# A change to a kernel

A Trainium2 kernel in Tile for eight cores. Each change is traced through the code before it is run; then its result is given, and at the end why.

## The inputs

From the reference program:

~~~python
kernel_name = 'mk_prb_d1_jaxref_r4_de97dd'
_drawn_inputs = setup_float32
def setup_float32(seed: int=0):
    np.random.seed(seed)
    _w = jnp.asarray
    def _L0_attn_setup():
        import jax, jax.numpy as jnp
        import numpy as np
        D_IN = 256
        D_OUT = 256
        key = jax.random.key(0)
        kx, kq, kk, kv = jax.random.split(key, 4)
        B, S = (4, 512)
        scale = 1.0 / np.sqrt(D_IN)
        return {'x': jax.random.normal(kx, (B, S, D_IN), dtype=jnp.float32), 'Wq': jax.random.normal(kq, (D_IN, D_OUT), dtype=jnp.float32) * scale, 'Wk': jax.random.normal(kk, (D_IN, D_OUT), dtype=jnp.float32) * scale, 'Wv': jax.random.normal(kv, (D_IN, D_OUT), dtype=jnp.float32) * scale}
    _L0_attn_in = _L0_attn_setup()
    def _L0_ffn_setup():
        import jax, jax.numpy as jnp
        import numpy as np
        DMODEL = 256
        N_EXPERTS = 16
        EXPERT_SIZE = 64
        K = 4
        key = jax.random.key(0)
        k1, k2, k3, k4 = jax.random.split(key, 4)
        std_sel = 1.0 / np.sqrt(DMODEL)
        std_val = 1.0 / np.sqrt(N_EXPERTS * EXPERT_SIZE)
        return {'x': jax.random.normal(k1, (4, 512, DMODEL), dtype=jnp.float32), 'expert_sel': jax.random.normal(k2, (N_EXPERTS, DMODEL), dtype=jnp.float32) * std_sel, 'keys': jax.random.normal(k3, (N_EXPERTS, DMODEL, EXPERT_SIZE), dtype=jnp.float32) * std_sel, 'values': jax.random.normal(k4, (N_EXPERTS, EXPERT_SIZE, DMODEL), dtype=jnp.float32) * std_val, 'route_scale': jnp.ones((1,), dtype=jnp.float32)}
    _L0_ffn_in = _L0_ffn_setup()
    _d = {'L0_attn_x': _L0_attn_in['x'], 'L0_attn_Wq': _L0_attn_in['Wq'], 'L0_attn_Wk': _L0_attn_in['Wk'], 'L0_attn_Wv': _L0_attn_in['Wv'], 'L0_ffn_expert_sel': _L0_ffn_in['expert_sel'], 'L0_ffn_keys': _L0_ffn_in['keys'], 'L0_ffn_values': _L0_ffn_in['values'], 'L0_ffn_route_scale': _L0_ffn_in['route_scale']}
    _x0 = _d['L0_attn_x']
    _d['L0_attn_x'] = jax.random.normal(jax.random.fold_in(jax.random.key(0), 1), (16, 1024, 256), dtype=_x0.dtype)
    del _x0
    return _d
def setup_float32(seed=0):
    import zlib
    import numpy as np
    out = dict(_drawn_inputs(seed))
    spreads = {}
    factors = {}
    for name, (base, spread) in spreads.items():
        noise = np.random.default_rng([zlib.crc32(name.encode()), seed]).standard_normal(out[name].shape)
        drawn = base * np.exp(spread * noise) if base else spread * noise
        out[name] = jnp.asarray(drawn.astype(out[name].dtype))
    for name, factor in factors.items():
        out[name] = (out[name] * factor).astype(out[name].dtype)
    return out
def setup_inputs():
    return {k: jnp.asarray(v).astype(jnp.bfloat16) for k, v in setup_float32(0).items()}
~~~

## The kernel

This version passes the check below.

~~~python
import concourse.bass as bass
import concourse.tile as tile
from concourse import mybir
from concourse.libnrt import (
    PhysicalAddress,
    get_dma_mask_from_physical,
    logical_to_physical_core_id,
)
from concourse.masks import make_identity
BF = mybir.dt.bfloat16
F32 = mybir.dt.float32
I32 = mybir.dt.int32
ACT = mybir.ActivationFunctionType
OP = mybir.AluOpType
AX = mybir.AxisListType
ET = mybir.EngineType
P = 128
D = 256
S = 1024
NB = 2
NT = 16
NE = 16
EPS = 1e-5
SCALE = 1.0 / 16.0
SIGMA8_LIMIT = 4.2**8
CHUNKS = ((0, 4), (4, 4), (8, 4), (12, 2), (14, 1), (15, 1))
def input_shard_spec():
    return {"L0_attn_x": (("core_a", "core_b", "hbm"), None, None)}
def kernel(tc, ins, outs):
    nc = tc.nc
    x_in = ins["L0_attn_x"]
    out = outs[0]
    with (
        tc.sbuf_pool(name="recv", bufs=1) as rp,
        tc.sbuf_pool(name="const", bufs=1) as cp,
        tc.sbuf_pool(name="main", bufs=1) as mp,
        tc.sbuf_pool(name="work", bufs=2) as wp,
        tc.tile_pool(name="dram", bufs=1, space=bass.MemoryType.DRAM) as dp,
        tc.psum_pool(name="ps", bufs=1) as pp,
    ):
        recv = [
            rp.tile([P, 7, nt, D], BF, name=f"recv{c}")
            for c, (_, nt) in enumerate(CHUNKS)
        ]
        ychunk = [
            rp.tile([P, nt, D], BF, name=f"y{c}") for c, (_, nt) in enumerate(CHUNKS)
        ]
        with tc.collective(
            replica_groups=[list(range(8))],
            shared_outs=[r[:] for r in recv],
            sems=len(CHUNKS),
        ) as cc:
            body(tc, nc, ins, x_in, out, cp, mp, wp, dp, pp, recv, ychunk, cc)
def body(tc, nc, ins, x_in, out, cp, mp, wp, dp, pp, recv, ychunk, cc):
    def bank(tag, bufs, shape=(P, 512), dtype=F32, name=None):
        return pp.tile(list(shape), dtype, tag=tag, bufs=bufs, name=name or f"ps_{tag}")
    wq = cp.tile([P, 2, D], BF, name="wq")
    wk = cp.tile([P, 2, D], BF, name="wk")
    wv = cp.tile([P, 2, D], BF, name="wv")
    xs = mp.tile([P, NT, D], BF, name="xs")
    ksb = cp.tile([P, 2, NE, 64], BF, name="ksb")
    vsb = cp.tile([P, 8, D], BF, name="vsb")
    sel = cp.tile([NE, D], BF, name="sel")
    rsc = cp.tile([P, 1], BF, name="rsc")
    xr = x_in.rearrange("b (t p) d -> p (b t) d", p=P)
    nc.scalar.dma_start(out=wq[:], in_=ins["L0_attn_Wq"].rearrange("(k p) e -> p k e", p=P))
    nc.sync.dma_start(out=xs[:, 0:4, :], in_=xr[:, 0:4, :])
    nc.scalar.dma_start(out=wk[:], in_=ins["L0_attn_Wk"].rearrange("(k p) e -> p k e", p=P))
    nc.sync.dma_start(out=xs[:, 4:8, :], in_=xr[:, 4:8, :])
    nc.scalar.dma_start(out=sel[:], in_=ins["L0_ffn_expert_sel"][:, :])
    nc.scalar.dma_start(out=wv[:], in_=ins["L0_attn_Wv"].rearrange("(k p) e -> p k e", p=P))
    nc.sync.dma_start(out=xs[:, 8:12, :], in_=xr[:, 8:12, :])
    nc.sync.dma_start(out=xs[:, 12:16, :], in_=xr[:, 12:16, :])
    keys = ins["L0_ffn_keys"]
    for k in range(2):
        nc.sync.dma_start(
            out=ksb[:, k, :, :],
            in_=keys[:, k * P : (k + 1) * P, :].rearrange("e p h -> p e h"),
        )
    nc.sync.dma_start(
        out=vsb[:],
        in_=ins["L0_ffn_values"].rearrange("e h d -> (e h) d").rearrange("(k p) d -> p k d", p=P),
    )
    nc.sync.dma_start(out=rsc[:], in_=ins["L0_ffn_route_scale"][:].partition_broadcast(P))
    ident = cp.tile([P, P], BF, name="ident")
    make_identity(nc, ident[:])
    tri = cp.tile([P, P], BF, name="tri")
    nc.gpsimd.memset(tri[:], 1.0)
    nc.gpsimd.affine_select(
        out=tri[:], in_=tri[:], compare_op=OP.is_ge, fill=0.0, base=0,
        pattern=[[1, P]], channel_multiplier=-1,
    )
    negm = cp.tile([P, P], F32, name="negm")
    nc.gpsimd.memset(negm[:], 0.0)
    nc.gpsimd.affine_select(
        out=negm[:], in_=negm[:], compare_op=OP.is_ge, fill=-3.0e38, base=0,
        pattern=[[-1, P]], channel_multiplier=1,
    )
    epst = cp.tile([P, 1], F32, name="epst")
    nc.vector.memset(epst[:], EPS)
    ones = cp.tile([P, 1], F32, name="ones")
    nc.vector.memset(ones[:], 1.0)
    vaug = mp.tile([P, NT, 258], BF, name="vaug")
    nc.gpsimd.memset(vaug[:, :, 256:257], 1.0)
    wt = []
    for nm, w in (("q", wq), ("k", wk)):
        pt = bank("h", 2, (P, 2, D), BF, name=f"pt{nm}")
        for e in range(2):
            for k in range(2):
                nc.tensor.transpose(pt[:, e, k * P : (k + 1) * P], w[:, k, e * P : (e + 1) * P], ident[:])
        t = cp.tile([P, 2, D], BF, name=f"w{nm}T")
        nc.vector.tensor_copy(t[:], pt[:])
        wt.append(t)
    wqT, wkT = wt
    pa = bank("s", 3, (P, 2, D), name="pa")
    for k in range(2):
        for e in range(2):
            nc.tensor.matmul(pa[:, k, :], wqT[:, e, k * P : (k + 1) * P], wkT[:, e, :], start=e == 0, stop=e == 1)
    a_bf = cp.tile([P, 2, D], BF, name="a_bf")
    nc.scalar.copy(a_bf[:], pa[:])
    ac = cp.tile([P, 2, D], BF, name="ac")
    acol = cp.tile([P, 2], F32, name="acol")
    nc.vector.tensor_copy(acol[:], pa[:, :, 128])
    for k in range(2):
        nc.vector.tensor_scalar(ac[:, k, :], pa[:, k, :], acol[:, k : k + 1], None, OP.subtract)
    pselT = bank("h", 2, (P, 2, NE), BF, name="pselT")
    for k in range(2):
        nc.tensor.transpose(pselT[:, k, :], sel[:, k * P : (k + 1) * P], ident[:NE, :NE])
    selT = cp.tile([P, 2, NE], BF, name="selT")
    nc.vector.tensor_copy(selT[:], pselT[:])
    prev = a_bf
    for rnd in range(2):
        pb = bank("s", 3, (P, 2, D), name=f"pb{rnd}")
        for m in range(2):
            for k in range(2):
                nc.tensor.matmul(pb[:, m, :], prev[:, k, m * P : (m + 1) * P], prev[:, k, :], start=k == 0, stop=k == 1)
        if rnd == 0:
            prev = cp.tile([P, 2, D], BF, name="gram")
            nc.scalar.copy(prev[:], pb[:])
    junk = cp.tile([P, 2, D], BF, name="junk")
    ssq = cp.tile([P, 1], F32, name="ssq")
    nc.scalar.activation(junk[:], pb[:], ACT.Square, accum_out=ssq[:])
    pf = bank("f", 1, (P, 512), name="pf")
    nc.tensor.matmul(pf[0:1, 0:1], ssq[:], ones[:], start=True, stop=True)
    okf = cp.tile([1, 1], I32, name="okf")
    nc.vector.tensor_scalar(okf[:], pf[0:1, 0:1], SIGMA8_LIMIT, None, OP.is_le)
    xnT = mp.tile([P, 2, NT * P], BF, name="xnT")
    xk1 = mp.tile([P, NT * P], BF, name="xk1")
    zT = mp.tile([P, 2, NT * P], BF, name="zT")
    mv = mp.tile([P, NT, 2], F32, name="mv")
    rstd = mp.tile([P, NT], F32, name="rstd")
    nmr = mp.tile([P, NT], F32, name="nmr")
    lgp = None
    pr = []
    for g in range(4):
        t0 = 4 * g
        st = wp.tile([P, 4, 6], F32, name="st", tag="st")
        for i in range(4):
            nc.vector.bn_stats(st[:, i, :], xs[:, t0 + i, :])
            nc.vector.bn_aggr(mv[:, t0 + i, :], st[:, i, :])
        lnv = wp.tile([P, 4], F32, name="lnv", tag="lnv")
        nc.scalar.activation(lnv[:], mv[:, t0 : t0 + 4, 1], ACT.Ln, bias=epst[:])
        nc.scalar.activation(rstd[:, t0 : t0 + 4], lnv[:], ACT.Exp, scale=-0.5)
        nc.vector.scalar_tensor_tensor(
            nmr[:, t0 : t0 + 4], mv[:, t0 : t0 + 4, 0], -1.0, rstd[:, t0 : t0 + 4], OP.mult, OP.mult
        )
        xn = wp.tile([P, 4, D], BF, name="xn", tag="xn")
        for i in range(4):
            t = t0 + i
            eng = nc.vector if (g == 0 or i % 2 == 0) else nc.gpsimd
            eng.tensor_scalar(xn[:, i, :], xs[:, t, :], rstd[:, t : t + 1], nmr[:, t : t + 1], OP.mult, OP.add)
        pt = bank("h", 2, (P, 2, 512), BF, name="ptx")
        for i in range(4):
            for k in range(2):
                nc.tensor.transpose(pt[:, k, i * P : (i + 1) * P], xn[:, i, k * P : (k + 1) * P], ident[:])
        q0, q1 = t0 * P, (t0 + 4) * P
        nc.vector.tensor_copy(xnT[:, :, q0:q1], pt[:])
        nc.gpsimd.tensor_copy(xk1[:, q0:q1], xnT[:, 1, q0:q1])
        nc.gpsimd.memset(xk1[0:1, q0:q1], 1.0)
        for m in range(2):
            pz = bank("s", 3, name="pz")
            for k in range(2):
                nc.tensor.matmul(pz[:], ac[:, k, m * P : (m + 1) * P], xnT[:, k, q0:q1], start=k == 0, stop=k == 1)
            nc.scalar.copy(zT[:, m, q0:q1], pz[:])
        if g % 2 == 0:
            lgp = bank("o", 1, (P, 8, NE), name="lgp")
        for j in range(2):
            pv = bank("s", 3, (P, 2, D), name="pv")
            for i in range(2):
                t = t0 + 2 * j + i
                for k in range(2):
                    xT = xnT[:, k, t * P : (t + 1) * P]
                    nc.tensor.matmul(pv[:, i, :], xT, wv[:, k, :], start=k == 0, stop=k == 1)
                    nc.tensor.matmul(lgp[:, t % 8, :], xT, selT[:, k, :], start=k == 0, stop=k == 1)
            t = t0 + 2 * j
            nc.scalar.copy(vaug[:, t : t + 2, 0:D], pv[:])
        if g % 2 == 1:
            e = wp.tile([P, 8, NE], F32, name="sige", tag="sige")
            nc.scalar.activation(e[:], lgp[:], ACT.Exp, scale=-1.0)
            pr.append(e)
    gb = []
    gsb = mp.tile([P, 8, NT * P], BF, name="gsb")
    for b in range(NB):
        e = pr[b]
        p1 = wp.tile([P, 8, NE], F32, name="p1", tag="p1")
        nc.vector.tensor_scalar(p1[:], e[:], 1.0, None, OP.add)
        prob = wp.tile([P, 8, NE], F32, name="prob", tag="prob")
        nc.vector.reciprocal(prob[:], p1[:])
        top = wp.tile([P, 8, 8], F32, name="top", tag="top")
        rest = wp.tile([P, 8, NE], F32, name="rest", tag="rest")
        for t in range(8):
            nc.vector.max(top[:, t, :], prob[:, t, :])
        ssum = wp.tile([P, 8], F32, name="ssum", tag="ssum")
        nc.vector.tensor_reduce(ssum[:], top[:, :, 0:4], AX.X, OP.add)
        nc.vector.memset(top[:, :, 4:8], -1.0)
        for t in range(8):
            nc.vector.match_replace(rest[:, t, :], top[:, t, :], prob[:, t, :], 0.0)
        nc.vector.tensor_scalar(ssum[:], ssum[:], 1e-9, None, OP.max)
        rs = wp.tile([P, 8], F32, name="rs", tag="rs")
        nc.vector.reciprocal(rs[:], ssum[:])
        nc.vector.tensor_scalar(rs[:], rs[:], rsc[:], None, OP.mult)
        nc.vector.tensor_tensor(prob[:], prob[:], rest[:], OP.subtract)
        gt = wp.tile([P, NE, 8], BF, name="gt", tag="gt")
        nc.vector.tensor_tensor(
            gt[:].rearrange("p e t -> p t e"), prob[:], rs[:].unsqueeze(2).to_broadcast([P, 8, NE]), OP.mult
        )
        pg = bank("f", 1, (P, P), BF, name="pg")
        nc.tensor.transpose(pg[:], gt[:].rearrange("p e t -> p (e t)"), ident[:])
        gT = wp.tile([P, P], BF, name="gT", tag="gT")
        nc.vector.tensor_copy(gT[:], pg[:])
        gd = dp.tile([P, P], BF, name=f"gd{b}")
        nc.sync.dma_start(out=gd[:], in_=gT[:])
        gv = gd[:].rearrange("(r o t) q -> o r (t q)", o=2, t=8)
        for h in range(2):
            for o in range(2):
                nc.sync.dma_start(
                    out=gsb[64 * o : 64 * o + 64, :, b * S + h * 512 : b * S + h * 512 + 512],
                    in_=gv[o, :, h * 512 : h * 512 + 512].partition_broadcast(64),
                )
    okv = nc.values_load(okf[:], engines=[ET.PE, ET.DVE, ET.SP], min_val=0, max_val=1)
    md = dp.tile([NT, P], BF, name="md")
    with tc.If(okv == 0):
        mx = mp.tile([P, NT], F32, name="mx")
        mx2 = mp.tile([P, NT, 2], F32, name="mx2")
        for t in range(NT):
            b, i = divmod(t, 8)
            ncols = (i + 1) * P
            for c in range(2):
                w = min(512, ncols - c * 512)
                if w <= 0:
                    continue
                ps = bank("s", 3, name="psm")
                for k in range(2):
                    nc.tensor.matmul(
                        ps[:, 0:w], zT[:, k, t * P : (t + 1) * P],
                        xnT[:, k, b * S + c * 512 : b * S + c * 512 + w], start=k == 0, stop=k == 1,
                    )
                if c * 512 + w == ncols:
                    nc.vector.tensor_tensor(ps[:, w - P : w], ps[:, w - P : w], negm[:], OP.add)
                nc.vector.tensor_reduce(mx2[:, t, c : c + 1], ps[:, 0:w], AX.X, OP.max)
            if i >= 4:
                nc.vector.tensor_tensor(mx[:, t : t + 1], mx2[:, t, 0:1], mx2[:, t, 1:2], OP.max)
            else:
                nc.vector.tensor_copy(mx[:, t : t + 1], mx2[:, t, 0:1])
        mneg = mp.tile([P, NT], BF, name="mneg")
        nc.vector.tensor_scalar(mneg[:], mx[:], -1.0, None, OP.mult)
        pm = bank("f", 1, (NT, P), BF, name="pm")
        nc.tensor.transpose(pm[:], mneg[:], ident[:])
        mT = mp.tile([NT, P], BF, name="mT")
        nc.vector.tensor_copy(mT[:], pm[:])
        nc.sync.dma_start(out=md[:], in_=mT[:])
        nc.sync.dma_start(out=zT[0:1, 1, :], in_=md[:].rearrange("t q -> (t q)").unsqueeze(0))
    state = {}
    def scores(g, j):
        b, hf = divmod(g, 2)
        pt = state[g]["pt"]
        lo = max(hf * 512, j * P)
        w = hf * 512 + 512 - lo
        ps = bank("s", 3, name="psc")
        q0 = b * S + lo
        k0 = b * S + j * P
        nc.tensor.matmul(ps[:, 0:w], xnT[:, 0, k0 : k0 + P], zT[:, 0, q0 : q0 + w], start=True, stop=False)
        nc.tensor.matmul(ps[:, 0:w], xk1[:, k0 : k0 + P], zT[:, 1, q0 : q0 + w], start=False, stop=True)
        off = lo - hf * 512
        nc.scalar.activation(pt[:, j, off : off + w], ps[:, 0:w], ACT.Exp, scale=SCALE)
        if j * P >= hf * 512:
            nc.gpsimd.affine_select(
                out=pt[:, j, off : off + P], in_=pt[:, j, off : off + P], compare_op=OP.is_ge, fill=0.0,
                base=0, pattern=[[1, P]], channel_multiplier=-1,
            )
    def ffn1(g, m):
        gh = state[g]["gh"]
        ph = bank("h", 2, name="ph")
        for k in range(2):
            nc.tensor.matmul(
                ph[:], ksb[:, k, 2 * m : 2 * m + 2, :].rearrange("p e h -> p (e h)"),
                xnT[:, k, g * 512 : g * 512 + 512], start=k == 0, stop=k == 1,
            )
        nc.vector.scalar_tensor_tensor(
            gh[:, m, :], ph[:], 0.0, gsb[:, m, g * 512 : g * 512 + 512], OP.max, OP.mult
        )
    def pv_part(g, i):
        b, hf = divmod(g, 2)
        pt = state[g]["pt"]
        t = 4 * g + i
        n = 4 * hf + i + 1
        po = bank("o", 1, (P, 257), name="po")
        for j in range(n):
            nc.tensor.matmul(
                po[:], pt[:, j, i * P : (i + 1) * P], vaug[:, b * 8 + j, 0:257], start=j == 0, stop=j == n - 1
            )
        rl = wp.tile([P, 1], F32, name="rl", tag="rl")
        nc.vector.reciprocal(rl[:], po[:, 256:257])
        t1 = wp.tile([P, D], F32, name="t1", tag="t1")
        nc.vector.scalar_tensor_tensor(t1[:], po[:, 0:D], rl[:], xs[:, t, :], OP.mult, OP.add)
        state[g][f"t1{i}"] = t1
    def ffn2(g, i):
        gh = state[g]["gh"]
        t = 4 * g + i
        pf = bank("f", 1, (P, D), name="pff")
        for m in range(8):
            nc.tensor.matmul(pf[:], gh[:, m, i * P : (i + 1) * P], vsb[:, m, :], start=m == 0, stop=m == 7)
        c = next(n for n, (a, k) in enumerate(CHUNKS) if a <= t < a + k)
        a, nt = CHUNKS[c]
        nc.vector.tensor_tensor(ychunk[c][:, t - a, :], state[g][f"t1{i}"][:], pf[:], OP.add)
        if t == a + nt - 1:
            ship(c)
    outv = out.rearrange("(r b) s d -> b s r d", b=2)
    def ship(c):
        a, nt = CHUNKS[c]
        for arm in tc.SwitchCoreId([ET.Pool, ET.SP], n=128):
            rank = arm.logical % 8
            base = arm.logical - rank
            dst = PhysicalAddress.from_phys(
                logical_to_physical_core_id(base, arm.node_id_4), node_id=arm.node_id_4
            )
            if rank:
                cc.remote_dma(
                    recv[c][:, rank - 1, :, :], ychunk[c][:], remote_sem=cc.sems[c],
                    pid=dst.pnc, routing_id=dst.rid,
                    dma_engine_mask=get_dma_mask_from_physical(arm.pa.phys, dst.phys),
                )
            else:
                if c == 0:
                    cc.wait_entry_barrier(synchronizes=[recv[0][:]])
                for t in range(a, a + nt):
                    b, i = divmod(t, 8)
                    nc.sync.dma_start(out=out[b, i * P : (i + 1) * P, :], in_=ychunk[c][:, t - a, :])
                inc = sum(
                    bin(
                        get_dma_mask_from_physical(
                            logical_to_physical_core_id(base + r, arm.node_id_4), dst.phys
                        )
                    ).count("1")
                    for r in range(1, 8)
                )
                cc.wait_inc(cc.sems[c], inc, acquire=[recv[c][:]])
                for t in range(a, a + nt):
                    b, i = divmod(t, 8)
                    nc.sync.dma_start(
                        out=outv[b, i * P : (i + 1) * P, 1:8, :], in_=recv[c][:, :, t - a, :]
                    )
    for step in range(5):
        g, pg_ = step, step - 1
        work_a, work_b = [], []
        if g < 4:
            state[g] = {
                "pt": wp.tile([P, 8, 512], BF, name="ptile", tag="ptile"),
                "gh": wp.tile([P, 8, 512], BF, name="gh", tag="gh"),
            }
            nk = 4 * (g % 2) + 4
            for j in range(8):
                if j < nk:
                    work_a.append(lambda g=g, j=j: scores(g, j))
                work_a.append(lambda g=g, j=j: ffn1(g, j))
        if pg_ >= 0:
            for i in range(4):
                work_b.append(lambda g=pg_, i=i: pv_part(g, i))
                work_b.append(lambda g=pg_, i=i: ffn2(g, i))
        n = max(len(work_a), len(work_b))
        ia = ib = 0
        for s in range(n):
            while ia * n < (s + 1) * len(work_a):
                work_a[ia]()
                ia += 1
            while ib * n < (s + 1) * len(work_b):
                work_b[ib]()
                ib += 1
~~~

## The check

Each version is built for the chip and then run in the instruction-level simulator with its race detector on. The run must end, and the outputs must be finite and agree with the reference within bounds. A version can fail by a data race, a semaphore race, a deadlock, NaN or inf, wrong values, a read of memory that it has not written, or a refusal by the build. The simulator fills memory that was never written with NaN and refuses most reads of bytes that still belong to an earlier tile. Tile gives a tile its slot at its first write; tiles of one tag take their slots in the order in which the code first writes them, while other ready work may be reordered; a deadlock over slots is found when the kernel is built. The race detector takes semaphore waits and drains, with what follows from them, as order. Queue order serves between TensorE's matmuls and transposes, except in the row-tile case below; on another engine it does not order a compute instruction's write after an earlier compute instruction's read, whatever the distance. It also counts as data races, when nothing orders them, two engines on one PSUM bank and 32-partition quadrant, reads included; two matmuls from different row tiles of one tiling mode into one bank and quadrant; and two Pool instructions in which different Q7 cores both read or both write the same 16 partitions, the cores being counted from each operand's start partition. A wait on an engine's compute instruction covers its earlier compute instructions. Most reads of SBUF or PSUM bytes last written under another tensor's name are refused, padding included.

## Change 1, to the kernel above

~~~diff
--- before.py
+++ after.py
@@ -23,7 +23,7 @@
 EPS = 1e-5
 SCALE = 1.0 / 16.0
 SIGMA8_LIMIT = 4.2**8
-CHUNKS = ((0, 4), (4, 4), (8, 4), (12, 2), (14, 1), (15, 1))
+CHUNKS = ((0, 2), (2, 2), (4, 2), (6, 2), (8, 2), (10, 2), (12, 2), (14, 1), (15, 1))
 def input_shard_spec():
     return {"L0_attn_x": (("core_a", "core_b", "hbm"), None, None)}
 def kernel(tc, ins, outs):
@@ -50,7 +50,8 @@
             shared_outs=[r[:] for r in recv],
             sems=len(CHUNKS),
         ) as cc:
-            body(tc, nc, ins, x_in, out, cp, mp, wp, dp, pp, recv, ychunk, cc)
+            with tc.manual_schedule(engines={ET.PE, ET.Activation, ET.DVE, ET.Pool}):
+                body(tc, nc, ins, x_in, out, cp, mp, wp, dp, pp, recv, ychunk, cc)
 def body(tc, nc, ins, x_in, out, cp, mp, wp, dp, pp, recv, ychunk, cc):
     def bank(tag, bufs, shape=(P, 512), dtype=F32, name=None):
         return pp.tile(list(shape), dtype, tag=tag, bufs=bufs, name=name or f"ps_{tag}")
@@ -82,53 +83,223 @@
         in_=ins["L0_ffn_values"].rearrange("e h d -> (e h) d").rearrange("(k p) d -> p k d", p=P),
     )
     nc.sync.dma_start(out=rsc[:], in_=ins["L0_ffn_route_scale"][:].partition_broadcast(P))
+    warm = cp.tile([P, 512], BF, name="warm")
+    nc.vector.memset(warm[:], 0.0)
+    ones = cp.tile([P, 1], F32, name="ones")
+    nc.vector.memset(ones[:], 1.0)
+    half = cp.tile([P, 4], F32, name="half")
+    nc.vector.memset(half[:], -0.5)
+    dume = cp.tile([P, 1], F32, name="dume")
+    nc.scalar.activation(dume[:], ones[:], ACT.Exp)
     ident = cp.tile([P, P], BF, name="ident")
     make_identity(nc, ident[:])
-    tri = cp.tile([P, P], BF, name="tri")
-    nc.gpsimd.memset(tri[:], 1.0)
-    nc.gpsimd.affine_select(
-        out=tri[:], in_=tri[:], compare_op=OP.is_ge, fill=0.0, base=0,
-        pattern=[[1, P]], channel_multiplier=-1,
-    )
     negm = cp.tile([P, P], F32, name="negm")
     nc.gpsimd.memset(negm[:], 0.0)
     nc.gpsimd.affine_select(
         out=negm[:], in_=negm[:], compare_op=OP.is_ge, fill=-3.0e38, base=0,
         pattern=[[-1, P]], channel_multiplier=1,
     )
-    epst = cp.tile([P, 1], F32, name="epst")
-    nc.vector.memset(epst[:], EPS)
-    ones = cp.tile([P, 1], F32, name="ones")
-    nc.vector.memset(ones[:], 1.0)
     vaug = mp.tile([P, NT, 258], BF, name="vaug")
     nc.gpsimd.memset(vaug[:, :, 256:257], 1.0)
+    def spin(n):
+        for _ in range(n):
+            pw = bank("o", 1, name="pw")
+            nc.tensor.matmul(pw[:], warm[:, 0:P], warm[:], start=True, stop=True)
+    xnT = mp.tile([P, 2, NT * P], BF, name="xnT")
+    xk1 = mp.tile([P, NT * P], BF, name="xk1")
+    zT = mp.tile([P, 2, NT * P], BF, name="zT")
+    mv = mp.tile([P, NT, 2], F32, name="mv")
+    rstd = mp.tile([P, NT], F32, name="rstd")
+    nmr = mp.tile([P, NT], F32, name="nmr")
+    ac = cp.tile([P, 2, D], BF, name="ac")
+    selT = cp.tile([P, 2, NE], BF, name="selT")
+    xns, pts, es, gts = {}, {}, {}, {}
+    gsb = mp.tile([P, 8, NT * P], BF, name="gsb")
+    def stats(g, lo=0, hi=4):
+        for t in range(4 * g + lo, 4 * g + hi):
+            st = wp.tile([P, 6], F32, name="st", tag="st", bufs=4)
+            nc.vector.bn_stats(st[:], xs[:, t, :])
+            nc.vector.bn_aggr(mv[:, t, :], st[:])
+    def scale(g):
+        sl = slice(4 * g, 4 * g + 4)
+        ve = wp.tile([P, 4], F32, name="ve", tag="ve")
+        nc.vector.tensor_scalar(ve[:], mv[:, sl, 1], EPS, None, OP.add)
+        nc.gpsimd.tensor_tensor(rstd[:, sl], ve[:], half[:], OP.pow)
+    def norm(g):
+        sl = slice(4 * g, 4 * g + 4)
+        nc.vector.scalar_tensor_tensor(nmr[:, sl], mv[:, sl, 0], -1.0, rstd[:, sl], OP.mult, OP.mult)
+        xn = wp.tile([P, 4, D], BF, name="xn", tag="xn")
+        xns[g] = xn
+        for i in range(4):
+            t = 4 * g + i
+            sc, bi = rstd[:, t : t + 1], nmr[:, t : t + 1]
+            if i < 2:
+                nc.vector.tensor_scalar(xn[:, i, :], xs[:, t, :], sc, bi, OP.mult, OP.add)
+            elif i == 2:
+                nc.scalar.activation(xn[:, i, :], xs[:, t, :], ACT.Identity, scale=sc, bias=bi)
+            else:
+                nc.gpsimd.tensor_scalar(xn[:, i, :], xs[:, t, :], sc, bi, OP.mult, OP.add)
+    def trans(g):
+        xn = xns.pop(g)
+        pt = bank("h", 3, (P, 2, 512), BF, name="ptx")
+        pts[g] = pt
+        for i in range(4):
+            for k in range(2):
+                nc.tensor.transpose(pt[:, k, i * P : (i + 1) * P], xn[:, i, k * P : (k + 1) * P], ident[:])
+    def trans_out(g):
+        pt = pts.pop(g)
+        q = slice(g * 512, g * 512 + 512)
+        nc.scalar.copy(xnT[:, 0, q], pt[:, 0, :])
+        nc.vector.tensor_copy(xnT[:, 1, q], pt[:, 1, :])
+        nc.gpsimd.tensor_copy(xk1[:, q], xnT[:, 1, q])
+        nc.gpsimd.memset(xk1[0:1, q], 1.0)
+    def zproj(g):
+        q = slice(g * 512, g * 512 + 512)
+        for m in range(2):
+            pz = bank("s", 3, name="pz")
+            for k in range(2):
+                nc.tensor.matmul(pz[:], ac[:, k, m * P : (m + 1) * P], xnT[:, k, q], start=k == 0, stop=k == 1)
+            if m == 0:
+                nc.scalar.copy(zT[:, m, q], pz[:])
+            else:
+                nc.vector.tensor_copy(zT[:, m, q], pz[:])
+    def vproj(g):
+        lgp = bank("o", 1, (P, 4, NE), name="lgp")
+        for j in range(2):
+            pv = bank("s", 3, (P, 2, D), name="pv")
+            for i in range(2):
+                t = 4 * g + 2 * j + i
+                for k in range(2):
+                    xT = xnT[:, k, t * P : (t + 1) * P]
+                    nc.tensor.matmul(lgp[:, 2 * j + i, :], xT, selT[:, k, :], start=k == 0, stop=k == 1)
+                    nc.tensor.matmul(pv[:, i, :], xT, wv[:, k, :], start=k == 0, stop=k == 1)
+            t = 4 * g + 2 * j
+            if j == 1:
+                e = wp.tile([P, 4, NE], F32, name="sige", tag="sige")
+                es[g] = e
+                nc.scalar.activation(e[:], lgp[:], ACT.Exp, scale=-1.0)
+            nc.scalar.copy(vaug[:, t : t + 2, 0:D], pv[:])
+    def gate(g):
+        e = es.pop(g)
+        prob = wp.tile([P, 4, NE], F32, name="prob", tag="prob")
+        nc.vector.tensor_scalar(e[:], e[:], 1.0, None, OP.add)
+        nc.vector.reciprocal(prob[:], e[:])
+        top = wp.tile([P, 4, 8], F32, name="top", tag="top")
+        rest = wp.tile([P, 4, NE], F32, name="rest", tag="rest")
+        for t in range(4):
+            nc.vector.max(top[:, t, :], prob[:, t, :])
+        ssum = wp.tile([P, 4], F32, name="ssum", tag="ssum")
+        nc.vector.tensor_reduce(ssum[:], top[:, :, 0:4], AX.X, OP.add)
+        nc.vector.memset(top[:, :, 4:8], -1.0)
+        for t in range(4):
+            nc.vector.match_replace(rest[:, t, :], top[:, t, :], prob[:, t, :], 0.0)
+        nc.vector.tensor_scalar(ssum[:], ssum[:], 1e-9, None, OP.max)
+        rs = wp.tile([P, 4], F32, name="rs", tag="rs")
+        nc.vector.reciprocal(rs[:], ssum[:])
+        nc.vector.tensor_tensor(prob[:], prob[:], rest[:], OP.subtract)
+        nc.vector.tensor_scalar(rs[:], rs[:], rsc[:], None, OP.mult)
+        gt = wp.tile([P, NE, 4], BF, name="gt", tag="gt")
+        gts[g] = gt
+        nc.vector.tensor_tensor(
+            gt[:].rearrange("p e t -> p t e"), prob[:], rs[:].unsqueeze(2).to_broadcast([P, 4, NE]), OP.mult
+        )
+    def gate_out(g):
+        gt = gts.pop(g)
+        pg = bank("f", 1, (64, P), BF, name="pg")
+        nc.tensor.transpose(pg[:], gt[:].rearrange("p e t -> p (e t)"), ident[:])
+        gT = wp.tile([64, P], BF, name="gT", tag="gT")
+        nc.scalar.copy(gT[:], pg[:])
+        gd = dp.tile([64, P], BF, name=f"gd{g}")
+        nc.sync.dma_start(out=gd[:], in_=gT[:])
+        gv = gd[:].rearrange("(r o t) q -> o r (t q)", o=2, t=4)
+        for o in range(2):
+            nc.sync.dma_start(
+                out=gsb[64 * o : 64 * o + 64, :, g * 512 : g * 512 + 512], in_=gv[o].partition_broadcast(64)
+            )
+    ghs = {}
+    def ffn1(g, m):
+        if g not in ghs:
+            ghs[g] = mp.tile([P, 8, 512], BF, name=f"gh{g}", tag=f"gh{g % 3}")
+        gh = ghs[g]
+        ph = bank("h", 3, name="ph")
+        for k in range(2):
+            nc.tensor.matmul(
+                ph[:], ksb[:, k, 2 * m : 2 * m + 2, :].rearrange("p e h -> p (e h)"),
+                xnT[:, k, g * 512 : g * 512 + 512], start=k == 0, stop=k == 1,
+            )
+        if g < 2 or m % 2 == 0:
+            nc.scalar.activation(gh[:, m, :], ph[:], ACT.Relu)
+            if g >= 2:
+                gating(g, m)
+        else:
+            nc.vector.scalar_tensor_tensor(
+                gh[:, m, :], ph[:], 0.0, gsb[:, m, g * 512 : g * 512 + 512], OP.max, OP.mult
+            )
+    def gating(g, m):
+        gh = ghs[g]
+        nc.vector.tensor_tensor(gh[:, m, :], gh[:, m, :], gsb[:, m, g * 512 : g * 512 + 512], OP.mult)
+    spin(6)
     wt = []
     for nm, w in (("q", wq), ("k", wk)):
-        pt = bank("h", 2, (P, 2, D), BF, name=f"pt{nm}")
+        pt = bank("h", 3, (P, 2, D), BF, name=f"pt{nm}")
         for e in range(2):
             for k in range(2):
                 nc.tensor.transpose(pt[:, e, k * P : (k + 1) * P], w[:, k, e * P : (e + 1) * P], ident[:])
         t = cp.tile([P, 2, D], BF, name=f"w{nm}T")
-        nc.vector.tensor_copy(t[:], pt[:])
+        nc.scalar.copy(t[:], pt[:])
         wt.append(t)
     wqT, wkT = wt
+    stats(0)
+    scale(0)
+    stats(1, 0, 2)
+    pselT = bank("f", 1, (P, 2, NE), BF, name="pselT")
+    for k in range(2):
+        nc.tensor.transpose(pselT[:, k, :], sel[:, k * P : (k + 1) * P], ident[:NE, :NE])
+    spin(1)
     pa = bank("s", 3, (P, 2, D), name="pa")
     for k in range(2):
         for e in range(2):
             nc.tensor.matmul(pa[:, k, :], wqT[:, e, k * P : (k + 1) * P], wkT[:, e, :], start=e == 0, stop=e == 1)
+    acol = cp.tile([P, 2], F32, name="acol")
+    nc.scalar.mul(acol[:], pa[:, :, 128], -1.0)
+    norm(0)
+    for k in range(2):
+        nc.scalar.activation(ac[:, k, :], pa[:, k, :], ACT.Identity, bias=acol[:, k : k + 1])
+    spin(2)
+    trans(0)
+    nc.vector.tensor_copy(selT[:], pselT[:])
+    trans_out(0)
+    stats(1, 2, 4)
+    scale(1)
     a_bf = cp.tile([P, 2, D], BF, name="a_bf")
-    nc.scalar.copy(a_bf[:], pa[:])
-    ac = cp.tile([P, 2, D], BF, name="ac")
-    acol = cp.tile([P, 2], F32, name="acol")
-    nc.vector.tensor_copy(acol[:], pa[:, :, 128])
-    for k in range(2):
-        nc.vector.tensor_scalar(ac[:, k, :], pa[:, k, :], acol[:, k : k + 1], None, OP.subtract)
-    pselT = bank("h", 2, (P, 2, NE), BF, name="pselT")
-    for k in range(2):
-        nc.tensor.transpose(pselT[:, k, :], sel[:, k * P : (k + 1) * P], ident[:NE, :NE])
-    selT = cp.tile([P, 2, NE], BF, name="selT")
-    nc.vector.tensor_copy(selT[:], pselT[:])
+    nc.vector.tensor_copy(a_bf[:], pa[:])
+    zproj(0)
+    vproj(0)
+    norm(1)
+    trans(1)
+    stats(2)
+    scale(2)
+    trans_out(1)
+    for m in range(4):
+        ffn1(0, m)
+    gate(0)
+    zproj(1)
+    vproj(1)
+    gate_out(0)
+    norm(2)
+    trans(2)
+    stats(3)
+    scale(3)
+    trans_out(2)
+    for m in range(4, 8):
+        ffn1(0, m)
+    gate(1)
+    zproj(2)
+    vproj(2)
+    gate_out(1)
     prev = a_bf
+    junk = cp.tile([P, 2, D], BF, name="junk")
+    ssq = cp.tile([P, 1], F32, name="ssq")
     for rnd in range(2):
         pb = bank("s", 3, (P, 2, D), name=f"pb{rnd}")
         for m in range(2):
@@ -137,106 +308,27 @@
         if rnd == 0:
             prev = cp.tile([P, 2, D], BF, name="gram")
             nc.scalar.copy(prev[:], pb[:])
-    junk = cp.tile([P, 2, D], BF, name="junk")
-    ssq = cp.tile([P, 1], F32, name="ssq")
-    nc.scalar.activation(junk[:], pb[:], ACT.Square, accum_out=ssq[:])
+            norm(3)
+            trans(3)
+            trans_out(3)
+        else:
+            nc.scalar.activation(junk[:], pb[:], ACT.Square, accum_out=ssq[:])
+    for m in range(4):
+        ffn1(1, m)
     pf = bank("f", 1, (P, 512), name="pf")
     nc.tensor.matmul(pf[0:1, 0:1], ssq[:], ones[:], start=True, stop=True)
     okf = cp.tile([1, 1], I32, name="okf")
     nc.vector.tensor_scalar(okf[:], pf[0:1, 0:1], SIGMA8_LIMIT, None, OP.is_le)
-    xnT = mp.tile([P, 2, NT * P], BF, name="xnT")
-    xk1 = mp.tile([P, NT * P], BF, name="xk1")
-    zT = mp.tile([P, 2, NT * P], BF, name="zT")
-    mv = mp.tile([P, NT, 2], F32, name="mv")
-    rstd = mp.tile([P, NT], F32, name="rstd")
-    nmr = mp.tile([P, NT], F32, name="nmr")
-    lgp = None
-    pr = []
-    for g in range(4):
-        t0 = 4 * g
-        st = wp.tile([P, 4, 6], F32, name="st", tag="st")
-        for i in range(4):
-            nc.vector.bn_stats(st[:, i, :], xs[:, t0 + i, :])
-            nc.vector.bn_aggr(mv[:, t0 + i, :], st[:, i, :])
-        lnv = wp.tile([P, 4], F32, name="lnv", tag="lnv")
-        nc.scalar.activation(lnv[:], mv[:, t0 : t0 + 4, 1], ACT.Ln, bias=epst[:])
-        nc.scalar.activation(rstd[:, t0 : t0 + 4], lnv[:], ACT.Exp, scale=-0.5)
-        nc.vector.scalar_tensor_tensor(
-            nmr[:, t0 : t0 + 4], mv[:, t0 : t0 + 4, 0], -1.0, rstd[:, t0 : t0 + 4], OP.mult, OP.mult
-        )
-        xn = wp.tile([P, 4, D], BF, name="xn", tag="xn")
-        for i in range(4):
-            t = t0 + i
-            eng = nc.vector if (g == 0 or i % 2 == 0) else nc.gpsimd
-            eng.tensor_scalar(xn[:, i, :], xs[:, t, :], rstd[:, t : t + 1], nmr[:, t : t + 1], OP.mult, OP.add)
-        pt = bank("h", 2, (P, 2, 512), BF, name="ptx")
-        for i in range(4):
-            for k in range(2):
-                nc.tensor.transpose(pt[:, k, i * P : (i + 1) * P], xn[:, i, k * P : (k + 1) * P], ident[:])
-        q0, q1 = t0 * P, (t0 + 4) * P
-        nc.vector.tensor_copy(xnT[:, :, q0:q1], pt[:])
-        nc.gpsimd.tensor_copy(xk1[:, q0:q1], xnT[:, 1, q0:q1])
-        nc.gpsimd.memset(xk1[0:1, q0:q1], 1.0)
-        for m in range(2):
-            pz = bank("s", 3, name="pz")
-            for k in range(2):
-                nc.tensor.matmul(pz[:], ac[:, k, m * P : (m + 1) * P], xnT[:, k, q0:q1], start=k == 0, stop=k == 1)
-            nc.scalar.copy(zT[:, m, q0:q1], pz[:])
-        if g % 2 == 0:
-            lgp = bank("o", 1, (P, 8, NE), name="lgp")
-        for j in range(2):
-            pv = bank("s", 3, (P, 2, D), name="pv")
-            for i in range(2):
-                t = t0 + 2 * j + i
-                for k in range(2):
-                    xT = xnT[:, k, t * P : (t + 1) * P]
-                    nc.tensor.matmul(pv[:, i, :], xT, wv[:, k, :], start=k == 0, stop=k == 1)
-                    nc.tensor.matmul(lgp[:, t % 8, :], xT, selT[:, k, :], start=k == 0, stop=k == 1)
-            t = t0 + 2 * j
-            nc.scalar.copy(vaug[:, t : t + 2, 0:D], pv[:])
-        if g % 2 == 1:
-            e = wp.tile([P, 8, NE], F32, name="sige", tag="sige")
-            nc.scalar.activation(e[:], lgp[:], ACT.Exp, scale=-1.0)
-            pr.append(e)
-    gb = []
-    gsb = mp.tile([P, 8, NT * P], BF, name="gsb")
-    for b in range(NB):
-        e = pr[b]
-        p1 = wp.tile([P, 8, NE], F32, name="p1", tag="p1")
-        nc.vector.tensor_scalar(p1[:], e[:], 1.0, None, OP.add)
-        prob = wp.tile([P, 8, NE], F32, name="prob", tag="prob")
-        nc.vector.reciprocal(prob[:], p1[:])
-        top = wp.tile([P, 8, 8], F32, name="top", tag="top")
-        rest = wp.tile([P, 8, NE], F32, name="rest", tag="rest")
-        for t in range(8):
-            nc.vector.max(top[:, t, :], prob[:, t, :])
-        ssum = wp.tile([P, 8], F32, name="ssum", tag="ssum")
-        nc.vector.tensor_reduce(ssum[:], top[:, :, 0:4], AX.X, OP.add)
-        nc.vector.memset(top[:, :, 4:8], -1.0)
-        for t in range(8):
-            nc.vector.match_replace(rest[:, t, :], top[:, t, :], prob[:, t, :], 0.0)
-        nc.vector.tensor_scalar(ssum[:], ssum[:], 1e-9, None, OP.max)
-        rs = wp.tile([P, 8], F32, name="rs", tag="rs")
-        nc.vector.reciprocal(rs[:], ssum[:])
-        nc.vector.tensor_scalar(rs[:], rs[:], rsc[:], None, OP.mult)
-        nc.vector.tensor_tensor(prob[:], prob[:], rest[:], OP.subtract)
-        gt = wp.tile([P, NE, 8], BF, name="gt", tag="gt")
-        nc.vector.tensor_tensor(
-            gt[:].rearrange("p e t -> p t e"), prob[:], rs[:].unsqueeze(2).to_broadcast([P, 8, NE]), OP.mult
-        )
-        pg = bank("f", 1, (P, P), BF, name="pg")
-        nc.tensor.transpose(pg[:], gt[:].rearrange("p e t -> p (e t)"), ident[:])
-        gT = wp.tile([P, P], BF, name="gT", tag="gT")
-        nc.vector.tensor_copy(gT[:], pg[:])
-        gd = dp.tile([P, P], BF, name=f"gd{b}")
-        nc.sync.dma_start(out=gd[:], in_=gT[:])
-        gv = gd[:].rearrange("(r o t) q -> o r (t q)", o=2, t=8)
-        for h in range(2):
-            for o in range(2):
-                nc.sync.dma_start(
-                    out=gsb[64 * o : 64 * o + 64, :, b * S + h * 512 : b * S + h * 512 + 512],
-                    in_=gv[o, :, h * 512 : h * 512 + 512].partition_broadcast(64),
-                )
+    gate(2)
+    zproj(3)
+    vproj(3)
+    gate_out(2)
+    for m in range(4, 8):
+        ffn1(1, m)
+    gate(3)
+    gate_out(3)
+    for m in range(8):
+        gating(0, m)
     okv = nc.values_load(okf[:], engines=[ET.PE, ET.DVE, ET.SP], min_val=0, max_val=1)
     md = dp.tile([NT, P], BF, name="md")
     with tc.If(okv == 0):
@@ -270,10 +362,12 @@
         nc.vector.tensor_copy(mT[:], pm[:])
         nc.sync.dma_start(out=md[:], in_=mT[:])
         nc.sync.dma_start(out=zT[0:1, 1, :], in_=md[:].rearrange("t q -> (t q)").unsqueeze(0))
-    state = {}
+    pps, xfs = {}, {}
     def scores(g, j):
         b, hf = divmod(g, 2)
-        pt = state[g]["pt"]
+        if g not in pps:
+            pps[g] = wp.tile([P, 8, 512], BF, name="ptile", tag="ptile")
+        pt = pps[g]
         lo = max(hf * 512, j * P)
         w = hf * 512 + 512 - lo
         ps = bank("s", 3, name="psc")
@@ -288,20 +382,18 @@
                 out=pt[:, j, off : off + P], in_=pt[:, j, off : off + P], compare_op=OP.is_ge, fill=0.0,
                 base=0, pattern=[[1, P]], channel_multiplier=-1,
             )
-    def ffn1(g, m):
-        gh = state[g]["gh"]
-        ph = bank("h", 2, name="ph")
-        for k in range(2):
-            nc.tensor.matmul(
-                ph[:], ksb[:, k, 2 * m : 2 * m + 2, :].rearrange("p e h -> p (e h)"),
-                xnT[:, k, g * 512 : g * 512 + 512], start=k == 0, stop=k == 1,
-            )
-        nc.vector.scalar_tensor_tensor(
-            gh[:, m, :], ph[:], 0.0, gsb[:, m, g * 512 : g * 512 + 512], OP.max, OP.mult
-        )
+    def ffn2(g, i):
+        gh = ghs[g]
+        t = 4 * g + i
+        pf = bank("f", 1, (P, D), name="pff")
+        for m in range(8):
+            nc.tensor.matmul(pf[:], gh[:, m, i * P : (i + 1) * P], vsb[:, m, :], start=m == 0, stop=m == 7)
+        xf = wp.tile([P, D], F32, name="xf", tag="xf", bufs=3)
+        nc.vector.tensor_tensor(xf[:], xs[:, t, :], pf[:], OP.add)
+        xfs[t] = xf
     def pv_part(g, i):
         b, hf = divmod(g, 2)
-        pt = state[g]["pt"]
+        pt = pps[g]
         t = 4 * g + i
         n = 4 * hf + i + 1
         po = bank("o", 1, (P, 257), name="po")
@@ -311,18 +403,9 @@
             )
         rl = wp.tile([P, 1], F32, name="rl", tag="rl")
         nc.vector.reciprocal(rl[:], po[:, 256:257])
-        t1 = wp.tile([P, D], F32, name="t1", tag="t1")
-        nc.vector.scalar_tensor_tensor(t1[:], po[:, 0:D], rl[:], xs[:, t, :], OP.mult, OP.add)
-        state[g][f"t1{i}"] = t1
-    def ffn2(g, i):
-        gh = state[g]["gh"]
-        t = 4 * g + i
-        pf = bank("f", 1, (P, D), name="pff")
-        for m in range(8):
-            nc.tensor.matmul(pf[:], gh[:, m, i * P : (i + 1) * P], vsb[:, m, :], start=m == 0, stop=m == 7)
         c = next(n for n, (a, k) in enumerate(CHUNKS) if a <= t < a + k)
         a, nt = CHUNKS[c]
-        nc.vector.tensor_tensor(ychunk[c][:, t - a, :], state[g][f"t1{i}"][:], pf[:], OP.add)
+        nc.vector.scalar_tensor_tensor(ychunk[c][:, t - a, :], po[:, 0:D], rl[:], xfs.pop(t)[:], OP.mult, OP.add)
         if t == a + nt - 1:
             ship(c)
     outv = out.rearrange("(r b) s d -> b s r d", b=2)
@@ -360,23 +443,20 @@
                     nc.sync.dma_start(
                         out=outv[b, i * P : (i + 1) * P, 1:8, :], in_=recv[c][:, :, t - a, :]
                     )
-    for step in range(5):
-        g, pg_ = step, step - 1
+    for g in range(5):
         work_a, work_b = [], []
         if g < 4:
-            state[g] = {
-                "pt": wp.tile([P, 8, 512], BF, name="ptile", tag="ptile"),
-                "gh": wp.tile([P, 8, 512], BF, name="gh", tag="gh"),
-            }
-            nk = 4 * (g % 2) + 4
+            for j in range(4 * (g % 2) + 4):
+                work_a.append(lambda g=g, j=j: scores(g, j))
+        if g < 2:
             for j in range(8):
-                if j < nk:
-                    work_a.append(lambda g=g, j=j: scores(g, j))
-                work_a.append(lambda g=g, j=j: ffn1(g, j))
-        if pg_ >= 0:
+                work_a.append(lambda g=g + 2, j=j: ffn1(g, j))
+        if g == 0:
+            work_a += [lambda m=m: gating(1, m) for m in range(8)]
+        else:
             for i in range(4):
-                work_b.append(lambda g=pg_, i=i: pv_part(g, i))
-                work_b.append(lambda g=pg_, i=i: ffn2(g, i))
+                work_b.append(lambda g=g - 1, i=i: ffn2(g, i))
+                work_b.append(lambda g=g - 1, i=i: pv_part(g, i))
         n = max(len(work_a), len(work_b))
         ia = ib = 0
         for s in range(n):
~~~

### Trace

1. The diff, in order:
- `CHUNKS` grows from 6 to 9 entries, so there are 9 `recv`/`ychunk` tiles and `sems=9`.
- `body` now runs under `tc.manual_schedule` for PE, Activation, DVE and Pool.
- `warm`, `half` and `dume` are new; `tri` and `epst` go; `spin` writes bank tag `o`.
- LayerNorm becomes `stats`/`scale`/`norm`/`trans`/`trans_out`, with `pow` on Pool and tag `h` at 3 buffers.
- `zproj`, `vproj`, `gate` and `gate_out` work per group of four tiles (`gd{g}` is [64,128]).
- `ffn1` uses `mp` tiles with tag `gh{g % 3}`, plus a separate `gating`.
- The prologue is laid out by hand, and `ffn2` now runs before `pv_part` through `xf` (3 buffers).
- The final loop is re-interleaved.

2. Chunks. 2·7+1+1 = 16 tiles, contiguous: starts 0, 2, 4, 6, 8, 10, 12, 14, 15. `ship(c)` fires when `t == a + nt - 1`, so at t = 1, 3, ..., 13, 14, 15. Each chunk has its own semaphore `cc.sems[c]`, and `inc` is computed per arm as before. `recv` keeps 7·16·512 = 57344 bytes per partition in total. These sizes agree.

3. PSUM banks. `o` 1, `s` 3, `h` 3, `f` 1: 8 banks, and `pselT` moved from `h` to `f`. Every `h` use says 3. `pw` is [128,512] F32, 2 KiB. This fits the eight 2 KiB banks that the Trainium skill gives on its PSUM page.

4. SBUF space, in bytes: recv 57344, y 8192, xs 8192, ksb 4096, vsb 4096, sel and weights 3584, warm/ident/negm 1792, vaug 8256, xnT 8192, xk1 4096, zT 8192, gsb 32768, gh 3·8192 = 24576, six 1 KiB constants 6144, ptile 16384, xn 4096, xf 3072, gating scratch near 3000. The sum is about 206000, against about 212992 usable (208 KiB). It fits with more than 5 KiB left.

5. New operands. Does Pool touch PSUM anywhere? `nc.gpsimd.tensor_tensor(rstd[:, sl], ve[:], half[:], OP.pow)` is all SBUF, and `nc.gpsimd.tensor_scalar` reads `xs`. `warm`, `half` and `ones` are memset before use. `acol` becomes -pa and is added as a bias, which equals the old subtraction. Row 0 of `xk1` is set to 1 after its copy, and Tile orders the two overlapping writes. No fault here.

6. Gating arithmetic. `gt` is [P, NE, 4], transposed to [64, P] with row e·4+t. `"(r o t) q -> o r (t q)"` with o=2, t=4 gives r=8 and e = 2r+o, so partitions 64·o..64·o+63 of `gsb[:, r]` get expert 2r+o, matching `ksb[:, k, 2*m : 2*m+2]`. relu times gate equals the old max-then-mult. Groups 0 and 1 are gated by `gating(0, m)` before the loop and `gating(1, m)` in step 0. Values close.

7. Slot order in the prologue. With engine order fixed, a tag closes if its old reader stands before the new writer in code. `pselT` (`f`) is read by `nc.vector.tensor_copy(selT[:], pselT[:])` before the first `gate_out`. `pa` is read by `a_bf` before `zproj(0)`. `lgp` is read inside its own `vproj`. `ptx` of each group is emptied in `trans_out`. `sige` is consumed by `gate(g)` one at a time, with 2 slots. All these readers precede the next writer in code.

8. Slot order of `gh`. The line is `ghs[g] = mp.tile([P, 8, 512], BF, name=f"gh{g}", tag=f"gh{g % 3}")`, and `mp` has `bufs=1`. Groups 0 and 3 share tag `gh0`, in a single slot. Are all readers of group 0's tile in front of group 3's first write? The readers are `ffn2(0, i)`, with `gh[:, m, i * P : (i + 1) * P]`.

9. Running the final loop. Step g=0: `work_a` is 4 scores, `ffn1(2, 0..7)` and 8 gatings, 20 items; `work_b` is empty. Group 2 uses tag `gh2`, which is free.
Step g=1: `work_a` is `scores(1, 0..7)` and then `ffn1(3, 0..7)`, 16 items. `work_b` is ffn2(0,0), pv(0,0), ffn2(0,1), pv(0,1), ffn2(0,2), pv(0,2), ffn2(0,3), pv(0,3), 8 items, so n=16.
One `work_a` item goes out per s. `while ib * n < (s + 1) * len(work_b)` sends work_b[k] out at s=2k, after that s's `work_a` item. The schedule is:
- s=0 ffn2(0,0), s=4 ffn2(0,1);
- s=8 `ffn1(3,0)`, then ffn2(0,2);
- s=9 `ffn1(3,1)`;
- s=10 `ffn1(3,2)`, then pv(0,2);
- s=11 `ffn1(3,3)`;
- s=12 `ffn1(3,4)`, then ffn2(0,3).
So group 3's first write stands at s=8, while group 0's last two readers stand at s=8 (behind it) and s=12.

10. Can ffn2(0,3) still run while that write waits? The first write is `nc.scalar.activation(gh[:, m, :], ph[:], ACT.Relu)` for m=0, on Activation. It needs the slot, hence the release of group 0's tile, hence the matmuls of ffn2(0,3) on PE.
PE's order is kept by `manual_schedule`. Before ffn2(0,3), PE has the `ph` matmuls of m=0, 1, 2, 3 and 4. Tag `h` has 3 buffers, so m=0, 1 and 2 fill them. The `ph` of m=3 needs the bank of m=0, which is freed only by that same Relu.
The cycle: Relu(3,0) waits for ffn2(0,3); ffn2(0,3) stands behind the matmul of ffn1(3,3) on PE; that matmul waits for Relu(3,0). All in-order links are inside engines named in the `manual_schedule` set.

11. Does something break the cycle? Bank `ph` for m=1 is read by DVE's `scalar_tensor_tensor`, which writes the same unallocated tile, so it waits as well. No other release reaches `h`. DVE is also stuck there, ahead of pv(0,2)'s `reciprocal`, which closes a second loop: `po` (tag `o`, one bank) of tile 2 is not freed.

12. Remaining places. `ptile` has 2 slots: group 2's first scores come in step 2, after pv(0,3) in step 1, so it closes. `xf` has 3 slots and each is consumed by the next `pv_part`. The `If` block uses `s` and `f`, whose earlier readers precede it.

13. Weighing. Chunks, banks, space, gating values and prologue slots all close. The one fault is the single `gh0` slot: group 3's write is ordered ahead of group 0's ffn2(0,2) and ffn2(0,3). It is certain wherever the named engines keep code order, and it would be found at the build as a slot deadlock. The doubt left is whether `manual_schedule` permits reordering, which its name and its engine set argue against. The forecast is a deadlock.

Verdict before the run: it deadlocks (chance of passing: 7 in 100).

### Result

The version deadlocked.

~~~text
concourse.bass_interp.DeadlockException: Deadlock detected!
Tile gh3_1204 (needed by I-1208, InstActivation from kernel.py::231) is waiting for a slot of tag 'gh0' of pool 'main' (bufs=1); all of that tag's slots are held by gh0_344.
Tile ph_1237 (needed by I-1238, InstMatmult from kernel.py::226) is waiting for a slot of tag 'h' of pool 'ps' (bufs=3); all of that tag's slots are held by ph_1205, ph_1221, ph_1225.
If the tiles on a line above must be live at the same time, raise bufs= for their tag or give some of them another tag.
Core 0, ins I-1209, InstTensorTensor from kernel.py::240 deadlocked waiting for instruction I-1208, InstActivation from kernel.py::231 to complete in instruction I-1209
Core 0, ins I-1220, InstTensorTensor from kernel.py::392 deadlocked waiting for instruction I-1209, InstTensorTensor from kernel.py::240 to start in instruction I-1220
Core 0, ins I-1224, InstTensorScalarPtr from kernel.py::235 deadlocked waiting for instruction I-1220, InstTensorTensor from kernel.py::392 to start in instruction I-1224
Core 0, ins I-1228, InstActivation from kernel.py::231 deadlocked waiting for instruction I-1208, InstActivation from kernel.py::231 to start in instruction I-1228
Core 0, ins I-1229, InstTensorTensor from kernel.py::240 deadlocked waiting for instruction I-1228, InstActivation from kernel.py::231 to complete in instruction I-1229
Core 0, ins I-1229, InstTensorTensor from kernel.py::240 deadlocked waiting for instruction I-1224, InstTensorScalarPtr from kernel.py::235 to start in instruction I-1229
Core 0, ins I-1235, InstReciprocal from kernel.py::405 deadlocked waiting for instruction I-1229, InstTensorTensor from kernel.py::240 to start in instruction I-1235
Core 0, ins I-1236, InstTensorScalarPtr from kernel.py::408 deadlocked waiting for instruction I-1235, InstReciprocal from kernel.py::405 to complete in instruction I-1236
[cut]
~~~

## Trying a fix

Steps 8 to 10 found it: gh3_1204 for I-1208 wants tag 'gh0', held by gh0_344, while ph_1237 for I-1238 lacks an 'h' bank. Group 3's `ffn1` must follow `ffn2(0, 3)`; a fourth 8192-byte tile would exceed the space of step 4.

~~~diff
--- before.py
+++ after.py
@@ -449,7 +449,7 @@
             for j in range(4 * (g % 2) + 4):
                 work_a.append(lambda g=g, j=j: scores(g, j))
-        if g < 2:
+        if g in (0, 2):
             for j in range(8):
-                work_a.append(lambda g=g + 2, j=j: ffn1(g, j))
+                work_a.append(lambda g=2 + g // 2, j=j: ffn1(g, j))
         if g == 0:
             work_a += [lambda m=m: gating(1, m) for m in range(8)]
~~~

Group 3's `ffn1` moves to step 2, after all of group 0's `ffn2` in step 1 and before group 3's `ffn2` in step 4. Step 1 becomes 8 and 8 items, step 2 becomes 12 and 8. No tile or byte is added. The `h` banks are then freed by Relus that no later matmul holds. What remains open is a fault that the deadlock hid, such as the values from `pow` or the nine semaphores; it should pass. Chance of passing: 84 in 100.

The patched version passed the check.

The pass confirms that group 3's `ffn1` in step 2 cures the fault; the version was not run on a chip. It gives up the overlap with group 0's last work. Emitting those eight calls at the end of step 1 would also do. "must follow" is too strong: `ffn1(3, 0)` to `ffn1(3, 2)` could stand between `ffn2(0, 2)` and `ffn2(0, 3)`, since the three `h` banks hold them and the `f` bank is freed ahead of their gating. "freed by Relus" holds for even `m`; DVE's `scalar_tensor_tensor` frees the rest.

## Why change 1 failed

The rule comes from the stated terms of the check: a tile gets its slot at its first write, and a deadlock over slots is found at the build. When all of the tag's slots are held, as with one slot here, that write therefore waits for the old tile's last reader. Before the change, tag `gh` had two slots in `wp`, and `ffn1` of a group came a step after the last `ffn2` of the group two back.

On a chip. The build stops while the instructions are being ordered, so no program exists and nothing reaches a chip.

The trace in hindsight. Steps 8 to 10 decided it. The readers named in step 8 leave out `gating(0, m)`, which also reads the tile; it stands before the loop, so the conclusion holds.

Step 11 is partly false: "DVE is also stuck there, ahead of pv(0,2)'s `reciprocal`, which closes a second loop". DVE is stuck ahead of it, but at I-1209, the gating that waits for I-1208. The held `po` closes no loop, since I-1208 does not wait for it.

The step missed the second loop that the code does hold, through tag `f`. `ffn2(0, 3)` needs the single `f` bank of `ffn2(0, 2)`, which I-1220 frees, and I-1220 stands behind I-1209 on DVE. The patched version breaks this loop too, because group 3's gating then comes after both.

In step 6, "equals the old max-then-mult" holds only up to rounding: `gh` is bf16, so where the Relu writes it first, the value is rounded once more before the product. The schedule of step 9 recounts correctly. The deadlock settles step 13's doubt in this case: the named engines did not reorder their way out. The pass bears out step 4's conclusion that the tiles fit, since the patched version adds none, though not its exact sum. It also shows that no second fault stood behind the slot deadlock in the check.

To carry over. When a schedule with fixed engine order reuses a slot of a tag, list the old tile's last reader and the new tile's first write in emitted order. If the write comes first, check whether any chain of waits, through engine order, data or another tag's buffers, leads from that reader back to the write.
